# A change to a kernel

A Trainium2 kernel in raw Bass. Each change is traced through the code before it is run; then its result is given, and at the end why.

## The inputs

From the reference program:

~~~python
kernel_name = 'mk_decoder_preln_d1_seqx_r4_8d13db'
~~~

The reference program's inputs, by name, type and shape:

~~~text
x: float32 [1, 2048, 256]
ctx_1024: float32 [1, 1601, 256]
mask_BxS2_ik0: int32 [1, 1601]
L0_attn_Wq: float32 [256, 256]
L0_attn_Wk: float32 [256, 256]
L0_attn_Wv: float32 [256, 256]
L0_xattn_Wq: float32 [256, 256]
L0_xattn_bq: float32 [256]
L0_xattn_Wk: float32 [256, 256]
L0_xattn_bk: float32 [256]
L0_xattn_Wv: float32 [256, 256]
L0_xattn_bv: float32 [256]
L0_ffn_w1: float32 [1024, 256]
L0_ffn_conv_w: float32 [1024, 1, 3]
L0_ffn_conv_b: float32 [1024]
L0_ffn_w2: float32 [256, 1024]
~~~

## The kernel

This version passes the check below. Parts that the changes do not touch are left out, as marked.

~~~python
from contextlib import ExitStack
import numpy as np
import concourse.bass as bass
from concourse import mybir
P = 128
T = 2048
D = 256
TILES = T // P
CH = D // P
S2 = 1601
KT = (S2 + P - 1) // P
LAST = S2 - (KT - 1) * P
H = 16
W = D // H
F = 1024
FT = F // P
BANK = 512
QB = T // BANK
HG = 4
# ... lines 20 to 28 left out
C_ROW = MASK_ROW + 2
ROWS = C_ROW + 2
HALF_ROWS = 64
PAIRS = H // 2
EXPONENT = 0x7F800000
GAIN = 256.0
# ... lines 35 to 40 stand in the diff
I32 = mybir.dt.int32
ALU = mybir.AluOpType
ACT = mybir.ActivationFunctionType
AX = mybir.AxisListType
def keys_in(kt):
    return LAST if kt == KT - 1 else P
class Steps:
    def __init__(self, engine, sem):
        self.engine, self.sem, self.n = engine, sem, 0
# ... lines 50 to 53 left out
    def need(self, n):
        self.engine.wait_ge(self.sem, n)
    def then(self, instruction):
        self.need(self.mark(instruction))
def build(nc, x, ctx_in, mask, wa, wx, bx, w1, w2, cw, cb, cos, sin, out):
    with ExitStack() as whole:
        def sb(stack, name, shape, dt=F32):
            return stack.enter_context(nc.sbuf_tensor(name, shape, dt))
        def ps(stack, name, shape, dt=F32):
            return stack.enter_context(nc.psum_tensor(name, shape, dt))
        def sem(name):
            return whole.enter_context(nc.semaphore(name))
        x_sb = sb(whole, "x_sb", [P, TILES, D])
        ctx_sb = sb(whole, "ctx_sb", [P, KT, D])
        wx_sb = sb(whole, "wx_sb", [P, CH, 3, D])
        bx_sb = sb(whole, "bx_sb", [P, 3, D])
        mask_i = sb(whole, "mask_i", [P, KT], I32)
        ident = sb(whole, "ident", [P, P])
        ident_b = sb(whole, "ident_b", [P, P], BF16)
        ident_h = sb(whole, "ident_h", [P, P], FP16)
        w1q = sb(whole, "w1q", [P, CH, F], BF16)
        w2q = sb(whole, "w2q", [P, FT, D], BF16)
# ... lines 76 to 79 left out
        stats = sb(whole, "stats", [P, TILES, 6])
        meanvar = sb(whole, "meanvar", [P, TILES, 2])
        var_eps = sb(whole, "var_eps", [P, TILES])
        std = sb(whole, "std", [P, TILES])
        rstd = sb(whole, "rstd", [P, TILES])
# ... lines 85 to 90 left out
        v_steps = Steps(nc.vector, dve_own)
        p_steps = Steps(nc.gpsimd, pool_own)
        a_steps = Steps(nc.scalar, act_own)
        PER = TILES // QB
        warm = sb(whole, "warm", [P, 1])
        def preload(function):
            nc.scalar.activation(warm[:], ident[:, 0:1], function)
        def transpose_group(pe, src, bank, c, t0):
            for t in range(PER):
# ... lines 100 to 108 stand in the diff
            with ExitStack() as st:
                normed = sb(st, "normed1", [P, TILES, D])
                normedT = sb(st, "normedT1", [P, CH, T])
                wa_sb = sb(st, "wa_sb", [P, CH, 3, D])
                cos_sb = sb(st, "cos_sb", [P, T])
                sin_sb = sb(st, "sin_sb", [P, T])
                odd_sin = sb(st, "odd_sin", [P, 2, BANK])
# ... lines 116 to 121 stand in the diff
                v_ps = [ps(st, f"v_ps{i}", [P, BANK]) for i in range(2)]
                x_loaded = [sem(f"x_loaded{c}") for c in range(QB)]
                wa_loaded = sem("wa_loaded")
                table_loaded = [sem(f"table_loaded{c}") for c in range(QB)]
                ffn_loaded = sem("ffn_loaded")
                consts = sem("consts")
# ... lines 128 to 130 left out
                tp_full = sem("tp1_full")
                tp_copied = sem("tp1_copied")
                qk_full = sem("qk_full")
                qk_read = sem("qk_read")
                qk_rotated = sem("qk_rotated")
                v_full = sem("v_full")
# ... lines 137 to 142 stand in the diff
                    for c in range(QB):
                        sp.dma_start(x_sb[:, c * PER:(c + 1) * PER, :],
                                     x[c * BANK:(c + 1) * BANK, :].rearrange("(t p) d -> p t d", p=P)).then_inc(x_loaded[c], 16)
                        for table, src in ((cos_sb, cos), (sin_sb, sin)):
                            sp.dma_start(table[:, c * BANK:(c + 1) * BANK], src[:, c * BANK:(c + 1) * BANK]).then_inc(table_loaded[c], 16)
                    sp.dma_start(w1f[:].rearrange("p (c f) -> p c f", c=CH), w1).then_inc(ffn_loaded, 16)
# ... lines 149 to 157 left out
                def _(act):
                    act.dma_start(wa_sb[:], wa).then_inc(wa_loaded, 16)
                    def copy_normedT(tb):
                        for c in range(CH):
                            n = tb * CH + c
                            act.wait_ge(tp_full, n + 1)
                            nc.scalar.activation(normedT[:, c, tb * BANK:(tb + 1) * BANK], tp[n % 2][:], ACT.Copy).then_inc(tp_copied, 1)
                    def norm_root(c):
# ... lines 166 to 175 stand in the diff
                        if tb == 0:
# ... lines 177 to 185 stand in the diff
                    nc.gpsimd.memset(ident_b[:], 0.0).then_inc(consts, 1)
                    nc.gpsimd.memset(ident_h[:], 0.0).then_inc(consts, 1)
                    nc.gpsimd.memset(causal[:], 0.0).then_inc(consts, 1)
                    nc.gpsimd.memset(ones_f[:], 1.0).then_inc(consts, 1)
                    pool.wait_ge(consts, 5)
                    for m in (ident, ident_b, ident_h):
                        nc.gpsimd.affine_select(out=m[:], in_=m[:], compare_op=ALU.not_equal, fill=1.0, base=0,
                                                pattern=[[-1, P]], channel_multiplier=1).then_inc(consts, 1)
# ... lines 194 to 204 stand in the diff
                        dve.wait_ge(x_loaded[c], 16)
                        part = slice(c * PER, (c + 1) * PER)
                        tiles = range(c * PER, (c + 1) * PER)
                        for t in tiles:
                            n = v_steps.mark(nc.vector.bn_stats(stats[:, t, :], x_sb[:, t, :]))
                        v_steps.need(n)
                        for t in tiles:
                            n = v_steps.mark(nc.vector.bn_aggr(meanvar[:, t, :], stats[:, t, :]))
                        v_steps.need(n)
                        nc.vector.tensor_scalar(var_eps[:, part], meanvar[:, part, 1], EPS, None, ALU.add).then_inc(var1, 1)
                        dve.wait_ge(std1, c + 1)
                        v_steps.then(nc.vector.reciprocal(rstd[:, part], std[:, part]))
# ... lines 217 to 243 stand in the diff
                @block.tensor
                def _(pe):
                    pe.wait_ge(consts, 9)
                    def transposes(tb):
                        for c in range(CH):
                            n = tb * CH + c
                            pe.wait_ge(normed1, PER * (tb + 1))
                            if n >= 2:
                                pe.wait_ge(tp_copied, n - 1)
                            transpose_group(pe, normed, tp[n % 2], c, tb * PER).then_inc(tp_full, 1)
                    transposes(0)
                    for tb in range(QB):
                        if 0 < tb and tb + 1 < QB:
                            transposes(tb + 1)
# ... lines 258 to 267 stand in the diff
                                                            normedT[:, c, tb * BANK:(tb + 1) * BANK], start=c == 0, stop=c == CH - 1)
                            last.then_inc(qk_full, 1)
                        if tb == 0:
                            transposes(1)
                        if tb == QB - 1:
                            pe.wait_ge(wabs_ready, 2)
                            pe.wait_ge(tp_copied, CH * QB)
                            nc.tensor.matmul(tp[0][:, 0:2], ones_f[:], wabs[:], start=True, stop=True).then_inc(wsum_ready, 1)
                        for j in range(2):
                            n = 2 * tb + j
                            if n >= 2:
                                pe.wait_ge(v_copied, n - 1)
                            for t in range(2):
                                for c in range(CH):
                                    last = nc.tensor.matmul(v_ps[n % 2][:, t * D:(t + 1) * D], normedT[:, c, (2 * n + t) * P:(2 * n + t + 1) * P],
                                                            wa_sb[:, c, 2, :], start=c == 0, stop=c == CH - 1)
# ... lines 284 to 293 stand in the diff
                tp = [ps(st, f"tp2_{i}", [P, BANK]) for i in range(2)]
                o_ps = [ps(st, f"o2_ps{i}", [P, BANK]) for i in range(2)]
                probs_clear = sem("probs_clear")
                s_full = sem("s_full")
# ... lines 298 to 308 stand in the diff
                through = []
                for i in range(TILES):
# ... lines 311 to 324 stand in the diff
                        if i:
                            pe.wait_ge(probs_ready, i)
                        wide = width(i)
# ... lines 328 to 356 stand in the diff
                        if tiles[0] == 0:
                            pe.wait_ge(probs_ready, i + 1)
# ... lines 359 to 373 stand in the diff
                        act.wait_ge(bias_ready, i + 1)
                        if i < 4:
                            act.wait_ge(probs_clear, i + 1)
                        if i >= 2:
# ... lines 378 to 402 stand in the diff
                        dve.wait_ge(x1_done, i + 1)
                        v_steps.then(nc.vector.bn_stats(stats[:, i, :], x_sb[:, i, :]))
# ... lines 405 to 416 stand in the diff
                    near = 3 * P
                    for cols in (slice(0, near), slice(near, T)):
                        for i in range(2):
                            nc.gpsimd.memset(probs[i][:, cols], 0.0).then_inc(probs_clear, 1)
                    for n, (src, dst) in enumerate(((w1f, w1q), (w2f, w2q))):
                        flat = dst[:].rearrange("p a b -> p (a b)")
                        p_steps.then(nc.gpsimd.tensor_scalar(w_round[:], src[:], wmean_inv[:, n:n + 1], 1.0, ALU.mult, ALU.min))
                        p_steps.then(nc.gpsimd.tensor_scalar(w_round[:], w_round[:], -1.0, ROUND, ALU.max, ALU.add))
                        p_steps.then(nc.gpsimd.tensor_scalar(flat, w_round[:], ROUND, None, ALU.subtract))
        quantiser = Levels(nc, x_sb, stats, meanvar, rstd, std, wmean, [sb(whole, f"level_parts{i}", [P, TILES, D], FP16) for i in range(2)],
                           {name: sb(whole, name, [P, TILES]) for name in ("peak", "raw_peak", "quant", "inverse", "dequant", "step")}, sem, v_steps)
        with ExitStack() as cross:
            key_feats = sb(cross, "key_feats", [P, PAIRS, KT * P], FP16)
            values_sb = sb(cross, "values_sb", [P, KT, H, 2 * W])
            q_all = sb(cross, "q_all", [P, TILES, D])
            q_tok = sb(cross, "q_tok", [P, QT, HG, HALF_ROWS], FP16)
            splits = QuerySplits(nc, q_all, q_tok, sem)
            with ExitStack() as st:
                normed = [sb(st, f"normed2_{i}", [P, PER, D]) for i in range(2)]
                normedT = [sb(st, f"normedT2_{i}", [P, CH, BANK]) for i in range(2)]
                ctxT = sb(st, "ctxT", [P, CH, KT * P])
                bq_scaled = sb(st, "bq_scaled", [P, D])
                ones_f = sb(st, "ones2_f", [P, P])
                wq_square = sb(st, "wq_square", [P, CH, D])
# ... lines 441 to 451 left out
                mask_parts = sb(st, "mask_parts", [P, KT, 2], FP16)
                NFK = 4
                k_f = sb(st, "k_f", [P, KT, D])
                key_tok = [sb(st, f"key_tok{i}", [P, H, HALF_ROWS], FP16) for i in range(NFK)]
                tp = [ps(st, f"tp3_{i}", [P, BANK]) for i in range(2)]
                q_ps = [ps(st, f"q_ps{i}", [P, BANK]) for i in range(2)]
                kv_ps = [ps(st, f"kv_ps{i}", [P, BANK]) for i in range(2)]
                kf_ps = [ps(st, f"kf_ps{i}", [P, PAIRS, P], FP16) for i in range(2)]
# ... lines 460 to 462 left out
                tp_full = sem("tp3_full")
                tp_copied = sem("tp3_copied")
# ... lines 465 to 487 left out
                def copy_ctx(n):
                    a, b = ctx_groups[n // CH]
                    cols = slice(a * P, min(b * P, S2))
                    return ctxT[:, n % CH, cols], tp[n % 2][:, 0:cols.stop - cols.start]
                @block.scalar
                def _(act):
                    act.wait_ge(var2, 1)
                    nc.scalar.activation(std[:], var_eps[:], ACT.Sqrt).then_inc(std2, 1)
                    act.wait_ge(wsum_read, 1)
                    nc.scalar.activation(q_norm[:], wq_sum[:], ACT.Sqrt, scale=float(D)).then_inc(norm_ready, 1)
                    for n in range(NCG):
                        act.wait_ge(tp_full, n + 1)
                        o, s = copy_ctx(n)
                        nc.scalar.activation(o, s, ACT.Copy).then_inc(tp_copied, 1)
                    def copy_normedT(tb):
                        for c in range(CH):
                            n = NCG + tb * CH + c
                            act.wait_ge(tp_full, n + 1)
                            if tb >= 2:
                                act.wait_ge(q_full, 2 * (tb - 1))
                            nc.scalar.activation(normedT[tb % 2][:, c, :], tp[n % 2][:], ACT.Copy).then_inc(tp_copied, 1)
                    def highs(kt):
# ... lines 510 to 512 left out
                        for n in (0, 2):
                            nc.scalar.activation(key_tok[b][0:k, :, n * W:(n + 1) * W], k_f[0:k, kt, :].rearrange("p (h w) -> p h w", h=H),
                                                 ACT.Copy).then_inc(high_ready, 1)
# ... lines 516 to 518 left out
                    nc.scalar.activation(root[:], ratio[:], ACT.Sqrt).then_inc(root_ready, 1)
# ... lines 520 to 525 left out
                    copy_normedT(QB - 1)
# ... lines 527 to 529 left out
                def _(pool):
                    nc.gpsimd.memset(ones_f[:], 1.0).then_inc(ones_ready, 1)
                    nc.gpsimd.memset(k_f[:, KT - 1, :], 0.0).then_inc(tail_clear, 1)
                    p_steps.then(nc.gpsimd.memset(values_sb[:, :, :, W:2 * W], 0.0))
# ... lines 534 to 536 left out
                    p_steps.then(nc.gpsimd.memset(q_tok[:], GAIN))
                    for b in range(NFK):
                        nc.gpsimd.memset(key_tok[b][:, :, C_ROW:ROWS], C_UNIT).then_inc(mask_done, 1)
                    for s in range(KT):
                        k, b = keys_in(s), s % NFK
                        pool.wait_ge(high_ready, 2 * (s + 1))
                        nc.gpsimd.tensor_tensor(key_tok[b][0:k, :, W:2 * W], k_f[0:k, s, :].rearrange("p (h w) -> p h w", h=H),
                                                key_tok[b][0:k, :, 0:W], ALU.subtract).then_inc(low_ready, 1)
# ... lines 545 to 548 left out
                def _(dve):
                    nc.vector.tensor_scalar(var_eps[:], meanvar[:, :, 1], EPS, None, ALU.add).then_inc(var2, 1)
                    dve.wait_ge(wx_loaded, 32)
                    nc.vector.tensor_tensor(wq_square[:], wx_sb[:, :, 0, :], wx_sb[:, :, 0, :], ALU.mult).then_inc(square_ready, 1)
                    v_steps.then(nc.vector.tensor_reduce(bq_peak[:], bx_sb[:, 0, :], AX.X, ALU.max, apply_absolute_value=True))
                    dve.wait_ge(mask_loaded, 16)
                    v_steps.then(nc.vector.tensor_scalar(mask_f[:], mask_i[:], 1.0, 10000.0, ALU.subtract, ALU.mult))
                    v_steps.then(nc.vector.tensor_copy(mask_parts[:, :, 0], mask_f[:]))
                    v_steps.then(nc.vector.tensor_tensor(mask_parts[:, :, 1], mask_f[:], mask_parts[:, :, 0], ALU.subtract))
                    dve.wait_ge(wsum_full, 1)
                    nc.vector.tensor_reduce(wq_sum[:], q_ps[0][:, 0:D], AX.X, ALU.max).then_inc(wsum_read, 1)
                    dve.wait_ge(std2, 1)
                    v_steps.then(nc.vector.reciprocal(rstd[:], std[:]))
                    def floor_power(value):
                        bits = value.bitcast(I32)
# ... lines 564 to 567 left out
                    def norm(tb):
                        if tb >= 2:
                            dve.wait_ge(tp_full, NCG + (tb - 1) * CH)
                        for t in range(PER):
                            tt = tb * PER + t
                            nc.vector.tensor_scalar(normed[tb % 2][:, t, :], x_sb[:, tt, :], meanvar[:, tt, 0:1], rstd[:, tt:tt + 1],
                                                    ALU.subtract, ALU.mult).then_inc(normed2, 1)
                    def queries(tb):
                        for j in range(2):
                            n = 2 * tb + j
                            dve.wait_ge(q_full, n + 1)
                            for t in range(2):
                                nc.vector.scalar_tensor_tensor(q_all[:, 2 * n + t, :], q_ps[n % 2][:, t * D:(t + 1) * D], q_unit[:, 0:1], bq_scaled[:],
                                                               ALU.mult, ALU.add).then_inc(q_ready, 1)
# ... lines 582 to 588 left out
                    for kt in range(KT):
                        k = keys_in(kt)
                        dve.wait_ge(kv_full, kt + 1)
                        nc.vector.tensor_tensor(k_f[0:k, kt, :], kv_ps[kt % 2][0:k, 0:D], bx_sb[0:k, 1, :], ALU.add).then_inc(kv_read, 1)
                        nc.vector.tensor_tensor(values_sb[0:k, kt, :, 0:W], kv_ps[kt % 2][0:k, D:2 * D].rearrange("p (h w) -> p h w", h=H),
                                                bx_sb[0:k, 2, :].rearrange("p (h w) -> p h w", h=H), ALU.add).then_inc(kv_read, 1)
                    dve.wait_ge(kv_read, 2 * KT)
                    v_steps.then(nc.vector.tensor_reduce(k_peak[:], k_f[:].rearrange("p t d -> p (t d)"), AX.X, ALU.max, apply_absolute_value=True))
                    nc.vector.tensor_scalar(k_diag[:], ident[:], k_peak[:, 0:1], None, ALU.mult).then_inc(diag_ready, 1)
# ... lines 598 to 601 left out
                    nc.vector.tensor_scalar(ratio[:], limit[:, 0:1], k_peak[:, 0:1], GAIN / TOP, ALU.mult, ALU.mult).then_inc(ratio_ready, 1)
# ... lines 603 to 608 left out
                    nc.vector.tensor_scalar(k_f[:].rearrange("p t d -> p (t d)"), k_f[:].rearrange("p t d -> p (t d)"), unit[:, 1:2], None, ALU.mult).then_inc(k_scaled, 1)
# ... lines 610 to 637 left out
                def _(pe):
# ... lines 639 to 644 left out
                    for n in range(NCG):
                        a, b = ctx_groups[n // CH]
                        if n >= 2:
                            pe.wait_ge(tp_copied, n - 1)
# ... lines 649 to 652 left out
                        last.then_inc(tp_full, 1)
                    for kt in range(KT):
                        k = keys_in(kt)
                        pe.wait_ge(tp_copied, CH * (kt // 4 + 1))
# ... lines 657 to 662 left out
                    def queries_up(tb):
                        pe.wait_ge(normed2, PER * (tb + 1))
                        for c in range(CH):
                            n = NCG + tb * CH + c
                            pe.wait_ge(tp_copied, n - 1)
                            transpose_group(pe, normed[tb % 2], tp[n % 2], c, 0).then_inc(tp_full, 1)
                    def queries(tb):
                        pe.wait_ge(tp_copied, NCG + CH * (tb + 1))
# ... lines 671 to 695 left out
                    nc.tensor.matmul(kv_ps[0][:, 0:P], ones_f[:], k_diag[:], start=True, stop=True).then_inc(peak_full, 1)
# ... lines 697 to 707 left out
QT = BANK // P
# ... lines 709 to 718 left out
SB = 3
# ... lines 720 to 742 left out
class Ring:
    def __init__(self):
        self.place, self.reads = {}, []
        count = {"max": 0, "feats": 0, "rows": 0, "out": 0}
# ... lines 747 to 772 left out
    def before(self, kind, r, j=0):
        p = self.place[kind, r, j]
        return self.reads[p - MB] if p >= MB else None
class Levels:
    def __init__(self, nc, x_sb, stats, meanvar, rstd, std, wmean, parts, rows, sem, v_steps):
        self.nc, self.x_sb, self.stats, self.meanvar, self.rstd, self.std = nc, x_sb, stats, meanvar, rstd, std
        self.wmean, self.parts, self.rows, self.v_steps = wmean, parts, rows, v_steps
# ... lines 780 to 788 left out
    def variances(self, tiles):
# ... lines 790 to 793 left out
        part = slice(tiles.start, tiles.stop)
        nc.vector.tensor_scalar(self.std[:, part], self.meanvar[:, part, 1], EPS, None, ALU.add).then_inc(self.var_ready, 1)
    def roots(self, act, tiles, count):
        part = slice(tiles.start, tiles.stop)
        act.wait_ge(self.var_ready, count)
        self.nc.scalar.activation(self.std[:, part], self.std[:, part], ACT.Sqrt).then_inc(self.std_ready, 1)
    def scales(self, part, n, ready):
        nc, then = self.nc, self.v_steps.then
# ... lines 802 to 804 left out
        nc.vector.tensor_scalar(self.quant[:, part], inverse[:, part], QMAX, None, ALU.mult).then_inc(ready, 1)
        if n:
            then(nc.vector.tensor_scalar(self.dequant[:, part], peak[:, part], 1.0 / QMAX, self.wmean[:, n:n + 1], ALU.mult, ALU.mult))
    def normalise(self, dve, block, normed):
        nc, v_steps = self.nc, self.v_steps
        part = slice(block * QT, (block + 1) * QT)
# ... lines 811 to 820 left out
        for i in range(QT):
            t = block * QT + i
            nc.vector.tensor_scalar(normed[:, i, :], normed[:, i, :], self.quant[:, t:t + 1], ROUND, ALU.mult, ALU.add).then_inc(self.rounded, 1)
    def finish(self, pool, block, normed):
        nc, step = self.nc, self.rows["step"]
        tiles = slice(block * QT, (block + 1) * QT)
        for i in range(QT):
            t = block * QT + i
            pool.wait_ge(self.rounded, t + 1)
            nc.gpsimd.tensor_scalar(normed[:, i, :], normed[:, i, :], -ROUND, step[:, t:t + 1], ALU.add, ALU.mult).then_inc(self.values_ready, 1)
        pool.wait_ge(self.values_ready, tiles.stop)
        high, low = self.parts
        nc.gpsimd.tensor_copy(high[:, tiles, :], normed[:, 0:QT, :]).then_inc(self.high_ready, 1)
        pool.wait_ge(self.high_ready, block + 1)
        nc.gpsimd.tensor_tensor(low[:, tiles, :], normed[:, 0:QT, :], high[:, tiles, :], ALU.subtract).then_inc(self.levels_ready, 1)
EARLY = QB - 1
EARLY_STEP = OUT_STEP + 1
class QuerySplits:
# ... lines 839 to 843 left out
    def split(self, pool, t0, g, count):
# ... lines 845 to 848 left out
        if count:
            pool.wait_ge(self.tok_used, count)
        nc.gpsimd.tensor_copy(part(0), src).then_inc(self.high_ready, 1)
        nc.gpsimd.tensor_copy(part(1), src).then_inc(self.tok_ready, 1)
        pool.wait_ge(self.high_ready, count + 1)
        nc.gpsimd.tensor_tensor(part(2), src, part(0), ALU.subtract).then_inc(self.tok_ready, 1)
def cross_attention(nc, x_sb, key_feats, values_sb, splits, quantiser, preload, stats, ident, ident_h, sb, ps, sem):
    with ExitStack() as st:
# ... lines 857 to 859 left out
        neg_max = sb(st, "xneg_max", [P, QT * HG])
# ... lines 861 to 865 left out
        total_inv = sb(st, "xtotal_inv", [P, QT, HG])
        normal = sb(st, "normal", [P, QT, HG, W])
        s_ps = [ps(st, f"xs_ps{i}", [P, BANK]) for i in range(SB)]
        m_ps = [ps(st, f"m_ps{i}", [P, BANK]) for i in range(MB)]
        o_ps = ps(st, "xo_ps", [P, BANK])
# ... lines 871 to 903 left out
        def _(pool):
            def finish_max(r):
                pool.wait_ge(neg_ready, r + 1)
                nc.gpsimd.tensor_scalar(shift[:], neg_max[:], 1.0 / C_UNIT, 0.0, ALU.mult, ALU.add).then_inc(shift_ready, 1)
# ... lines 908 to 913 left out
                nc.gpsimd.tensor_tensor(max_tok[:, :, :, 1, :], by_head, max_tok[:, :, :, 0, :], ALU.subtract).then_inc(max_tok_ready, 1)
            def residual(r):
                qb, g = divmod(r, GROUPS)
                view = out_sb[:].rearrange("p (t h w) -> p t h w", t=QT, h=HG)
                pool.wait_ge(total_ready, r + 1)
                pool.wait_ge(out_read, r + 1)
                nc.gpsimd.tensor_tensor(normal[:], view[:, :, :, 0:W], total_inv[:].rearrange("p t (h a) -> p t h a", a=1).to_broadcast([P, QT, HG, W]),
                                        ALU.mult).then_inc(normal_ready, 1)
                pool.wait_ge(normal_ready, r + 1)
                heads = x_sb[:, qb * QT:(qb + 1) * QT, g * HG * W:(g + 1) * HG * W]
                nc.gpsimd.tensor_tensor(heads, heads, normal[:].rearrange("p t h w -> p t (h w)"), ALU.add).then_inc(x2_ready, 1)
# ... lines 925 to 946 left out
        def _(act):
            def feats(r):
                act.wait_ge(feats_full, r + 1)
                bank = m_ps[ring.bank("feats", r)][:].bitcast(FP16)
                nc.scalar.activation(q_feats[r % GROUPS][:], bank.rearrange("p (a n) -> p a n", a=HG // 2), ACT.Copy).then_inc(feats_read, 1)
            def rows(r):
# ... lines 953 to 956 left out
                nc.scalar.activation(max_rows[:], bank[0:2 * HG, 0:BANK], ACT.Copy).then_inc(rows_read, 1)
                act.wait_ge(rows_read, r + 1)
                act.sem_inc(max_rows_ready, 1)
            def copy_out(r):
# ... lines 961 to 963 left out
                nc.scalar.activation(outT[:], o_ps[:], ACT.Copy).then_inc(out_copied, 1)
            def out_rows(r):
# ... lines 966 to 968 left out
                nc.scalar.activation(out_sb[:], m_ps[ring.bank("out", r)][:], ACT.Copy).then_inc(out_read, 1)
# ... lines 970 to 972 left out
            for r in range(ROUNDS):
                for k in range(STEPS):
# ... lines 975 to 977 left out
                    for h in range(HG):
                        act.wait_ge(scores_ready, n * HG + h + 1)
                        nc.scalar.activation(probs[n % 2][0:keys, h, :], score_bank(r, k, h)[0:keys, :], ACT.Exp,
                                             scale=1.0 / GAIN).then_inc(exps_done, 1)
# ... lines 982 to 995 left out
        def _(dve):
            def maxes(js, r):
                for j in js:
# ... lines 999 to 1003 left out
                    if c < WIDE:
                        nc.vector.tensor_reduce(parts[:, t, h, c:c + 1], bank[:], AX.X, ALU.max).then_inc(max_read, 1)
                    else:
                        nc.vector.tensor_reduce(parts[:, :, h, c], bank[:, 0:QT * TAIL].rearrange("p (t n) -> p t n", t=QT), AX.X, ALU.max).then_inc(max_read, 1)
            def finish_max(r):
# ... lines 1009 to 1011 left out
                nc.vector.tensor_reduce(neg_max[:], part_max[r % 2][:].rearrange("p t h c -> p (t h) c"), AX.X, ALU.max, negate=True).then_inc(neg_ready, 1)
            def inverse(r):
# ... lines 1014 to 1017 left out
                nc.vector.reciprocal(total_inv[:], view[:, :, :, W]).then_inc(total_ready, 1)
# ... lines 1019 to 1046 left out
        def _(pe):
# ... lines 1048 to 1098 left out
            def values(r, k, part):
                n, keys, g = r * STEPS + k, keys_in(k), r % GROUPS
                cols = slice(part * BANK // 2, (part + 1) * BANK // 2)
                pe.wait_ge(exps_done, (n + 1) * HG)
                if k == 0 and r:
                    pe.wait_ge(out_copied, r)
                for h in range(HG):
                    last = nc.tensor.matmul(o_ps[h * 32:(h + 1) * 32, cols], values_sb[0:keys, k, g * HG + h, :], probs[n % 2][0:keys, h, cols],
                                            start=k == 0 and part == 0, stop=k == STEPS - 1 and part == 1, tile_position=(0, h * 32), skip_group_check=True)
                if part:
                    last.then_inc(values_done, 1)
# ... lines 1110 to 1149 left out
def feed_forward(nc, x_sb, out, ident, ident_h, w1q, w2q, cw_sb, cb_sb, quantiser, preload, sb, ps, sem, v_steps):
    PER = TILES // QB
    with ExitStack() as st:
# ... lines 1153 to 1201 left out
        def _(pe):
# ... lines 1203 to 1211 left out
            def hidden(i):
# ... lines 1213 to 1218 left out
                for lo in range(0, n, BANK):
                    hi = min(lo + BANK, n)
# ... lines 1221 to 1273 left out
        def _(act):
# ... lines 1275 to 1277 left out
            def centre(i):
# ... lines 1279 to 1282 left out
                nc.scalar.activation(conv[i % NCONV][:, 0:e - a], h_ps[i % 2][:, 1:1 + e - a], ACT.Identity, bias=cb_sb[:, f:f + 1],
                                     scale=cw_scaled[:, 3 * f + 1:3 * f + 2]).then_inc(centre_done, 1)
# ... lines 1285 to 1333 left out
        def _(dve):
# ... lines 1335 to 1360 left out
            def residual(n):
                dve.wait_ge(y_full, n + 1)
                for t in range(2):
                    tile = 2 * n + t
                    nc.vector.scalar_tensor_tensor(x_sb[:, tile, :], y_ps[n % 2][:, t * D:(t + 1) * D], dequant[:, tile:tile + 1],
                                                   x_sb[:, tile, :], ALU.mult, ALU.add).then_inc(y_read, 1)
# ... lines 1367 to 1398 left out
def kernel(**inputs):
# ... lines 1400 to 1409 left out
    bias = np.stack([a["L0_xattn_bq"], a["L0_xattn_bk"], a["L0_xattn_bv"]])
# ... lines 1411 to 1435 left out
~~~

## The check

Each version is built for the chip and then run in the instruction-level simulator with its race detector on. The run must end, and the outputs must be finite and agree with the reference within bounds. A version can fail by a data race, a semaphore race, a deadlock, NaN or inf, wrong values, a read of memory that it has not written, or a refusal by the build. The simulator fills memory that was never written with NaN and refuses most reads of bytes that still belong to an earlier tile.

## Change 1, to the kernel above

~~~diff
--- before.py
+++ after.py
@@ -35,6 +35,9 @@
 TOP = 8192.0
 LEAST = 1e-3
 C_UNIT = 32768.0
+PART_TOP = 32768.0
+PART_LEAST = 1e-12
+PROB_LOG = 14.0 * 0.6931471805599453
 F32 = mybir.dt.float32
 BF16 = mybir.dt.bfloat16
 FP16 = mybir.dt.float16
@@ -100,9 +103,11 @@
                 last = nc.tensor.transpose(bank[:, t * P:(t + 1) * P], src[:, t0 + t, c * P:(c + 1) * P], ident[:])
             return last
         with ExitStack() as attn:
-            qT = sb(attn, "qT", [P, CH, T])
-            kT = sb(attn, "kT", [P, CH, T])
-            v_sb = sb(attn, "v_sb", [P, TILES, D])
+            qk_parts = [[sb(attn, f"{name}T_{part}", [P, CH, T], FP16) for part in ("high", "low")] for name in "qk"]
+            v_parts = [sb(attn, f"v_{part}", [P, TILES, D], FP16) for part in ("high", "low")]
+            part_unit = sb(attn, "part_unit", [P, 3])
+            part_back = sb(attn, "part_back", [P, 3])
+            exp_scale = sb(attn, "exp_scale", [P, 1])
             w1f = sb(attn, "w1f", [P, CH * F])
             w2f = sb(attn, "w2f", [P, FT * D])
             causal = sb(attn, "causal", [P, P + 1], BF16)
@@ -116,6 +121,9 @@
                 odd_cos = sb(st, "odd_cos", [P, 2, BANK])
                 ones_f = sb(st, "ones_f", [P, P])
                 wabs = sb(st, "wabs", [P, 2])
+                turned = [sb(st, f"turned{i}", [P, CH, BANK]) for i in range(2)]
+                wa_square = sb(st, "wa_square", [P, CH, 3, D])
+                wa_norm = sb(st, "wa_norm", [P, 3])
                 tp = [ps(st, f"tp1_{i}", [P, BANK]) for i in range(2)]
                 even_ps = [ps(st, f"even_ps{i}", [P, BANK]) for i in range(2)]
                 odd_ps = [ps(st, f"odd_ps{i}", [P, BANK]) for i in range(2)]
@@ -137,6 +145,14 @@
                 v_copied = sem("v_copied")
                 wabs_ready = sem("wabs_ready")
                 wsum_ready = sem("wsum_ready")
+                squares_ready = sem("wa_squares")
+                norms_full = sem("wa_norms_full")
+                norms_read = sem("wa_norms_read")
+                norm_root_ready = sem("wa_norm_root")
+                units_ready = sem("part_units")
+                qk_high = sem("qk_high")
+                qk_low = sem("qk_low")
+                v_high = sem("v_high")
                 block = st.enter_context(nc.Block())
                 @block.sync
                 def _(sp):
@@ -166,10 +182,18 @@
                         part = slice(c * PER, (c + 1) * PER)
                         act.wait_ge(var1, c + 1)
                         nc.scalar.activation(std[:, part], var_eps[:, part], ACT.Sqrt).then_inc(std1, 1)
+                    def high_qk(n):
+                        cols = slice(n // 2 * BANK, (n // 2 + 1) * BANK)
+                        act.wait_ge(qk_rotated, 2 * (n + 1))
+                        nc.scalar.activation(qk_parts[n % 2][0][:, :, cols], turned[n % 2][:], ACT.Copy,
+                                             scale=part_unit[:, n % 2:n % 2 + 1]).then_inc(qk_high, 1)
                     norm_root(0)
                     copy_normedT(0)
                     norm_root(1)
+                    act.wait_ge(norms_read, 1)
+                    nc.scalar.activation(wa_norm[:], wa_norm[:], ACT.Sqrt, scale=2.0 * D).then_inc(norm_root_ready, 1)
                     norm_root(2)
+                    act.wait_ge(units_ready, 1)
                     for tb in range(QB):
                         if tb + 1 < QB:
                             copy_normedT(tb + 1)
@@ -177,9 +201,10 @@
                             norm_root(3)
                         for j in range(2):
                             n = tb * 2 + j
+                            high_qk(n)
                             act.wait_ge(v_full, n + 1)
-                            nc.scalar.activation(v_sb[:, 2 * n:2 * n + 2, :], v_ps[n % 2][:].rearrange("p (t d) -> p t d", t=2),
-                                                 ACT.Copy).then_inc(v_copied, 1)
+                            nc.scalar.activation(v_parts[0][:, 2 * n:2 * n + 2, :], v_ps[n % 2][:].rearrange("p (t d) -> p t d", t=2),
+                                                 ACT.Copy, scale=part_unit[:, 2:3]).then_inc(v_high, 1)
                 @block.gpsimd
                 def _(pool):
                     nc.gpsimd.memset(ident[:], 0.0).then_inc(consts, 1)
@@ -194,11 +219,10 @@
                     nc.gpsimd.affine_select(out=causal[:], in_=causal[:], compare_op=ALU.is_ge, fill=MASKED, base=1,
                                             pattern=[[-1, P + 1]], channel_multiplier=1).then_inc(consts, 1)
                     for n in range(2 * QB):
-                        dst = (qT, kT)[n % 2]
-                        cols = slice(n // 2 * BANK, (n // 2 + 1) * BANK)
+                        dst = turned[n % 2]
                         pool.wait_ge(qk_read, 4 * (n + 1))
-                        nc.gpsimd.tensor_tensor(dst[:, 0, cols], dst[:, 0, cols], odd_sin[:, n % 2, :], ALU.subtract).then_inc(qk_rotated, 1)
-                        nc.gpsimd.tensor_tensor(dst[:, 1, cols], dst[:, 1, cols], odd_cos[:, n % 2, :], ALU.add).then_inc(qk_rotated, 1)
+                        nc.gpsimd.tensor_tensor(dst[:, 0, :], dst[:, 0, :], odd_sin[:, n % 2, :], ALU.subtract).then_inc(qk_rotated, 1)
+                        nc.gpsimd.tensor_tensor(dst[:, 1, :], dst[:, 1, :], odd_cos[:, n % 2, :], ALU.add).then_inc(qk_rotated, 1)
                 @block.vector
                 def _(dve):
                     def norm(c):
@@ -217,27 +241,61 @@
                         for t in tiles:
                             nc.vector.tensor_scalar(normed[:, t, :], x_sb[:, t, :], meanvar[:, t, 0:1], rstd[:, t:t + 1],
                                                     ALU.subtract, ALU.mult).then_inc(normed1, 1)
+                    def part_units():
+                        dve.wait_ge(norms_full, 1)
+                        nc.vector.tensor_reduce(wa_norm[:, 0:2], even_ps[1][:].rearrange("p (j d) -> p j d", j=2), AX.X, ALU.max)
+                        nc.vector.tensor_reduce(wa_norm[:, 2:3], odd_ps[1][:, 0:D], AX.X, ALU.max).then_inc(norms_read, 1)
+                        dve.wait_ge(norm_root_ready, 1)
+                        v_steps.then(nc.vector.tensor_scalar(wa_norm[:], wa_norm[:], PART_LEAST, None, ALU.max))
+                        v_steps.then(nc.vector.reciprocal(part_unit[:], wa_norm[:]))
+                        v_steps.then(nc.vector.tensor_scalar(part_unit[:], part_unit[:], PART_TOP, None, ALU.mult))
+                        bits = part_unit[:].bitcast(I32)
+                        v_steps.then(nc.vector.tensor_scalar(bits, bits, EXPONENT, None, ALU.bitwise_and))
+                        v_steps.then(nc.vector.reciprocal(part_back[:], part_unit[:]))
+                        nc.vector.tensor_scalar(exp_scale[:], part_back[:, 0:1], part_back[:, 1:2], float(D) ** -0.5, ALU.mult, ALU.mult).then_inc(units_ready, 1)
+                    def low_qk(n):
+                        cols = slice(n // 2 * BANK, (n // 2 + 1) * BANK)
+                        high, low = qk_parts[n % 2]
+                        dve.wait_ge(qk_high, n + 1)
+                        for c in range(CH):
+                            nc.vector.scalar_tensor_tensor(low[:, c, cols], turned[n % 2][:, c, :], part_unit[:, n % 2:n % 2 + 1], high[:, c, cols],
+                                                           ALU.mult, ALU.subtract).then_inc(qk_low, 1)
+                    def low_v(n):
+                        high, low = v_parts
+                        dve.wait_ge(v_high, n + 1)
+                        nc.vector.scalar_tensor_tensor(low[:, 2 * n:2 * n + 2, :].rearrange("p t d -> p (t d)"), v_ps[n % 2][:], part_unit[:, 2:3],
+                                                       high[:, 2 * n:2 * n + 2, :].rearrange("p t d -> p (t d)"), ALU.mult, ALU.subtract).then_inc(v_copied, 1)
                     norm(0)
+                    dve.wait_ge(wa_loaded, 16)
+                    nc.vector.tensor_tensor(wa_square[:], wa_sb[:], wa_sb[:], ALU.mult).then_inc(squares_ready, 1)
                     norm(1)
+                    part_units()
                     norm(2)
+                    dve.wait_ge(units_ready, 1)
                     for n in range(2 * QB):
                         if n == 1:
                             norm(3)
                         if n % 2 == 0:
                             dve.wait_ge(table_loaded[n // 2], 32)
-                        dst = (qT, kT)[n % 2]
+                        dst = turned[n % 2]
                         cols = slice(n // 2 * BANK, (n // 2 + 1) * BANK)
                         if n >= 2:
-                            dve.wait_ge(qk_rotated, 2 * (n - 1))
+                            low_qk(n - 2)
+                            dve.wait_ge(qk_low, CH * (n - 1))
                         dve.wait_ge(qk_full, n + 1)
-                        for o, i, tab in ((dst[:, 0, cols], even_ps, cos_sb), (odd_sin[:, n % 2, :], odd_ps, sin_sb),
-                                          (dst[:, 1, cols], even_ps, sin_sb), (odd_cos[:, n % 2, :], odd_ps, cos_sb)):
+                        for o, i, tab in ((dst[:, 0, :], even_ps, cos_sb), (odd_sin[:, n % 2, :], odd_ps, sin_sb),
+                                          (dst[:, 1, :], even_ps, sin_sb), (odd_cos[:, n % 2, :], odd_ps, cos_sb)):
                             nc.vector.tensor_tensor(o, i[n % 2][:], tab[:, cols], ALU.mult).then_inc(qk_read, 1)
+                        if n >= 2:
+                            low_v(n - 2)
                         if n in (4, 5):
                             if n == 4:
                                 dve.wait_ge(ffn_loaded, 64)
                             nc.vector.tensor_reduce(wabs[:, n - 4:n - 3], (w1f, w2f)[n - 4][:], AX.X, ALU.add,
                                                     apply_absolute_value=True).then_inc(wabs_ready, 1)
+                    for n in range(2 * QB - 2, 2 * QB):
+                        low_qk(n)
+                        low_v(n)
                     dve.wait_ge(wsum_ready, 1)
                     v_steps.then(nc.vector.tensor_scalar(wmean[:], tp[0][:, 0:2], 1.0 / (F * D), TINY, ALU.mult, ALU.max))
                     v_steps.then(nc.vector.reciprocal(wmean_inv[:], wmean[:]))
@@ -258,10 +316,18 @@
                         pe.wait_ge(tp_copied, CH * (tb + 1))
                         if tb == 0:
                             pe.wait_ge(wa_loaded, 16)
+                            pe.wait_ge(squares_ready, 1)
+                            for c in range(CH):
+                                nc.tensor.matmul(even_ps[1][:], ones_f[:], wa_square[:, c, 0:2, :].rearrange("p j d -> p (j d)"), start=c == 0, stop=c == CH - 1)
+                            for c in range(CH):
+                                last = nc.tensor.matmul(odd_ps[1][:, 0:D], ones_f[:], wa_square[:, c, 2, :], start=c == 0, stop=c == CH - 1)
+                            last.then_inc(norms_full, 1)
                         for j in range(2):
                             n = 2 * tb + j
                             if n >= 2:
                                 pe.wait_ge(qk_read, 4 * (n - 1))
+                            elif n:
+                                pe.wait_ge(norms_read, 1)
                             for half, dst in enumerate((even_ps, odd_ps)):
                                 for c in range(CH):
                                     last = nc.tensor.matmul(dst[n % 2][:], wa_sb[:, c, j, half * P:(half + 1) * P],
@@ -284,10 +350,11 @@
                             last.then_inc(v_full, 1)
             with ExitStack() as st:
                 probs = [sb(st, f"probs2_{i}", [P, T]) for i in range(2)]
-                probsT = sb(st, "probsT", [P, 4, BANK])
+                probsT = [sb(st, f"probsT_{part}", [P, 4, BANK], FP16) for part in ("high", "low")]
                 neg_max = sb(st, "neg_max", [P, TILES])
                 bias = sb(st, "bias", [P, TILES])
                 total = sb(st, "total", [P, TILES])
+                total_back = sb(st, "total_back", [P, TILES])
                 total_inv = sb(st, "total_inv", [P, TILES])
                 w_round = sb(st, "w_round", [P, CH * F])
                 s_ps = ps(st, "s_ps", [P, T])
@@ -298,11 +365,11 @@
                 bias_ready = sem("bias_ready")
                 probs_ready = sem("probs_ready")
                 tp_full = sem("tp2_full")
-                tp_copied = [sem("tp2_copied_act"), sem("tp2_copied_dve")]
+                tp_high = sem("tp2_high")
+                tp_low = sem("tp2_low")
                 pv_done = sem("pv_done")
                 x1_done = sem("x1_done")
                 block = st.enter_context(nc.Block())
-                SCALE = float(D) ** -0.5
                 def width(i):
                     return min((i + 1) * P + 1, T)
                 groups = []
@@ -311,14 +378,6 @@
                     tiles = (width(i) + P - 1) // P
                     groups += [(i, range(a, min(a + 4, tiles))) for a in range(0, tiles, 4)]
                     through.append(len(groups))
-                copier, nth = [], []
-                for i in range(TILES):
-                    copier += [(0, 0, 1, 0, 1)[g] for g in range(through[i] - (through[i - 1] if i else 0))]
-                for g in range(len(groups)):
-                    nth.append(copier[:g + 1].count(copier[g]))
-                def own(i, engine):
-                    first = through[i - 1] if i else 0
-                    return [g for g in range(first, through[i]) if copier[g] == engine]
                 @block.tensor
                 def _(pe):
                     def scores(i):
@@ -328,29 +387,33 @@
                         for b in range((wide + BANK - 1) // BANK):
                             cols = slice(b * BANK, min((b + 1) * BANK, wide))
                             lo, hi = max(cols.start, i * P), cols.stop
-                            q = qT[:, :, i * P:(i + 1) * P]
-                            nc.tensor.matmul(s_ps[:, cols], q[:, 0, :], kT[:, 0, cols], start=True, stop=False)
-                            if hi > lo:
-                                nc.tensor.matmul(s_ps[:, lo:hi], ident_b[:], causal[:, lo - i * P:hi - i * P], start=False, stop=False)
-                            last = nc.tensor.matmul(s_ps[:, cols], q[:, 1, :], kT[:, 1, cols], start=False, stop=True)
+                            (q_high, q_low), (k_high, k_low) = qk_parts
+                            for c in range(CH):
+                                q = [part[:, c, i * P:(i + 1) * P] for part in (q_high, q_low)]
+                                nc.tensor.matmul(s_ps[:, cols], q[0], k_high[:, c, cols], start=c == 0, stop=False)
+                                if c == 0 and hi > lo:
+                                    nc.tensor.matmul(s_ps[:, lo:hi], ident_b[:], causal[:, lo - i * P:hi - i * P], start=False, stop=False)
+                                nc.tensor.matmul(s_ps[:, cols], q[0], k_low[:, c, cols], start=False, stop=False)
+                                last = nc.tensor.matmul(s_ps[:, cols], q[1], k_high[:, c, cols], start=False, stop=c == CH - 1)
                         last.then_inc(s_full, 1)
                     def transposes(g):
                         i, tiles = groups[g]
                         if g >= 2:
-                            pe.wait_ge(tp_copied[copier[g - 2]], nth[g - 2])
+                            pe.wait_ge(tp_low, g - 1)
                         for n, j in enumerate(tiles):
                             last = nc.tensor.transpose(tp[g % 2][:, n * P:(n + 1) * P], probs[i % 2][:, j * P:(j + 1) * P], ident[:])
                         last.then_inc(tp_full, 1)
                     def values(g):
                         i, tiles = groups[g]
-                        pe.wait_ge(tp_copied[copier[g]], nth[g])
+                        pe.wait_ge(tp_low, g + 1)
                         if tiles[0] == 0 and i >= 2:
                             pe.wait_ge(x1_done, i - 1)
                         final = g == through[i] - 1
                         for n, j in enumerate(tiles):
                             k = min(P, width(i) - j * P)
-                            last = nc.tensor.matmul(o_ps[i % 2][:, 0:D], probsT[0:k, g % 4, n * P:(n + 1) * P], v_sb[0:k, j, :],
-                                                    start=j == 0, stop=final and n == len(tiles) - 1)
+                            for p, v in ((0, 0), (0, 1), (1, 0)):
+                                last = nc.tensor.matmul(o_ps[i % 2][:, 0:D], probsT[p][0:k, g % 4, n * P:(n + 1) * P], v_parts[v][0:k, j, :],
+                                                        start=j == 0 and (p, v) == (0, 0), stop=final and n == len(tiles) - 1 and p == 1)
                         last.then_inc(pv_done, 1)
                     scores(0)
                     for g, (i, tiles) in enumerate(groups):
@@ -359,15 +422,12 @@
                             if i + 1 < TILES:
                                 scores(i + 1)
                         transposes(g)
-                        if g:
-                            values(g - 1)
-                    values(len(groups) - 1)
-                def copy_group(engine, copy, g):
-                    engine.wait_ge(tp_full, g + 1)
-                    if g >= 4:
-                        engine.wait_ge(pv_done, g - 3)
-                    n = len(groups[g][1]) * P
-                    copy(probsT[:, g % 4, 0:n], tp[g % 2][:, 0:n]).then_inc(tp_copied[copier[g]], 1)
+                        if g >= 2:
+                            values(g - 2)
+                    for g in range(len(groups) - 2, len(groups)):
+                        values(g)
+                def groups_of(i):
+                    return range(through[i - 1] if i else 0, through[i])
                 @block.scalar
                 def _(act):
                     def exps(i):
@@ -378,25 +438,36 @@
                             act.wait_ge(tp_full, through[i - 2])
                         wide = width(i)
                         nc.scalar.activation(probs[i % 2][:, 0:wide], s_ps[:, 0:wide], ACT.Exp, bias=bias[:, i:i + 1],
-                                             scale=SCALE, accum_out=total[:, i:i + 1]).then_inc(probs_ready, 1)
+                                             scale=exp_scale[:, 0:1], accum_out=total[:, i:i + 1]).then_inc(probs_ready, 1)
+                    def high(g):
+                        act.wait_ge(tp_full, g + 1)
+                        if g >= 4:
+                            act.wait_ge(pv_done, g - 3)
+                        n = len(groups[g][1]) * P
+                        nc.scalar.activation(probsT[0][:, g % 4, 0:n], tp[g % 2][:, 0:n], ACT.Copy).then_inc(tp_high, 1)
                     preload(ACT.Exp)
                     exps(0)
                     for i in range(TILES):
-                        for n, g in enumerate(own(i, 0) + [None] * 2):
-                            if n == 2 and i + 1 < TILES:
+                        mine = groups_of(i)
+                        for g in mine:
+                            if g == max(mine.stop - 2, mine.start) and i + 1 < TILES:
                                 exps(i + 1)
-                            if g is not None:
-                                copy_group(act, lambda o, s: nc.scalar.activation(o, s, ACT.Copy), g)
+                            high(g)
                     preload(ACT.Sqrt)
                 @block.vector
                 def _(dve):
                     def row_max(i):
                         dve.wait_ge(s_full, i + 1)
                         v_steps.then(nc.vector.tensor_reduce(neg_max[:, i:i + 1], s_ps[:, 0:width(i)], AX.X, ALU.max, negate=True))
-                        nc.vector.tensor_scalar(bias[:, i:i + 1], neg_max[:, i:i + 1], SCALE, None, ALU.mult).then_inc(bias_ready, 1)
+                        nc.vector.tensor_scalar(bias[:, i:i + 1], neg_max[:, i:i + 1], exp_scale[:, 0:1], PROB_LOG, ALU.mult, ALU.add).then_inc(bias_ready, 1)
+                    def low(g):
+                        dve.wait_ge(tp_high, g + 1)
+                        n = len(groups[g][1]) * P
+                        nc.vector.tensor_tensor(probsT[1][:, g % 4, 0:n], tp[g % 2][:, 0:n], probsT[0][:, g % 4, 0:n], ALU.subtract).then_inc(tp_low, 1)
                     def residual(i):
                         dve.wait_ge(probs_ready, i + 1)
-                        v_steps.then(nc.vector.reciprocal(total_inv[:, i:i + 1], total[:, i:i + 1]))
+                        v_steps.then(nc.vector.reciprocal(total_back[:, i:i + 1], total[:, i:i + 1]))
+                        v_steps.then(nc.vector.tensor_scalar(total_inv[:, i:i + 1], total_back[:, i:i + 1], part_back[:, 2:3], None, ALU.mult))
                         dve.wait_ge(pv_done, through[i])
                         nc.vector.scalar_tensor_tensor(x_sb[:, i, :], o_ps[i % 2][:, 0:D], total_inv[:, i:i + 1], x_sb[:, i, :],
                                                        ALU.mult, ALU.add).then_inc(x1_done, 1)
@@ -405,12 +476,13 @@
                         nc.vector.bn_aggr(meanvar[:, i, :], stats[:, i, :])
                     row_max(0)
                     for i in range(TILES):
-                        if i + 1 < TILES:
-                            row_max(i + 1)
-                        if i:
-                            residual(i - 1)
-                        for g in own(i, 1):
-                            copy_group(dve, nc.vector.tensor_copy, g)
+                        mine = groups_of(i)
+                        for g in mine:
+                            if g == mine.start and i + 1 < TILES:
+                                row_max(i + 1)
+                            low(g)
+                            if i and g == min(mine.start + 1, mine.stop - 1):
+                                residual(i - 1)
                     residual(TILES - 1)
                 @block.gpsimd
                 def _(pool):
~~~

### Trace

1. The diff, in order.
   - Constants: adds `PART_TOP`, `PART_LEAST`, `PROB_LOG`.
   - Attention buffers: `qT`, `kT` and `v_sb` become FP16 high and low pairs; `part_unit`, `part_back` and `exp_scale` are added.
   - Phase 1 buffers: adds `turned[2]`, `wa_square`, `wa_norm` and eight semaphores.
   - ACT: adds `high_qk`, a root of `wa_norm`, and a scaled copy into `v_parts[0]`.
   - Pool: rotates `turned` in place of `qT`/`kT`.
   - DVE: adds squares, `part_units`, `low_qk`, `low_v`.
   - PE: adds norm matmuls into `even_ps[1]`, `odd_ps[1]`.
   - Phase 2: `probsT` is a pair, `tp_copied` becomes `tp_high`/`tp_low`, three-product matmuls, lag of two groups, rewritten ACT and DVE loops.

2. Space. `qT`+`kT`+`v_sb` were 16+16+16 KiB; the pairs are 4×8+2×8 = 48 KiB. Phase 1 adds `turned` 8 KiB and `wa_square` 6 KiB. The printed large buffers come to about 188 KiB against about 208 KiB usable. `probsT` stays 8 KiB. PSUM in phase 1 is still eight banks, and in phase 2 4+2+2.

3. Start of phase 1: can it lock? DVE runs `norm(0)`, squares, `norm(1)`, `part_units`.
   - PE needs `tp_copied` 2, which ACT's `copy_normedT(0)` gives, then `squares_ready` 1, already issued after `norm(0)`; it raises `norms_full`.
   - ACT does `norm_root(1)` before waiting `norms_read`, so `norm(1)` can end.
   - DVE raises `norms_read`, ACT the root, DVE `units_ready`. ACT's `norm_root(2)` needs `var1` 3 from `norm(2)`, which follows `part_units`.

   No cycle.

4. Norm banks. PE's n=0 uses `even_ps[0]`/`odd_ps[0]`; n=1 waits `norms_read` 1 before overwriting bank 1; n=2 waits `qk_read` 4. Could the first reduction, which carries no increment, still be reading `even_ps[1]` or writing `wa_norm[:, 0:2]` when the second raises `norms_read`? The second is behind it on the same queue. The Trainium skill's PSUM page calls the Vector queue strict FIFO and says engine-attached increments fire on completion; its Vector page says the next op does not start until the pipe empties, though a next op that is not held starts earlier, and warns that this alone is no fence for a same-engine read. The consumers here are ACT and PE, released by the later instruction's completion, so ordering holds, with a small residual doubt about how the detector treats it. DVE rereads `wa_norm` only after ACT's root.

5. The q/k loop.
   - n=0: DVE writes `turned[0]`, `qk_read` 4; Pool raises `qk_rotated` to 2; `high_qk(0)` waits 2 and raises `qk_high` 1.
   - n=1: `norm(3)` needs `std1` 4, which ACT gives after `copy_normedT(1)`, whose `tp_full` 4 comes from PE `transposes(1)`, free after `norms_read`.
   - n=2: `low_qk(0)` waits `qk_high` 1, raises `qk_low` to 2; the wait `CH * (n - 1)` is 2. Thus Pool, ACT and DVE are all finished with `turned[0]` before it is rewritten.
   - n=7: `low_qk(5)`, `qk_low` 12 = 2×6. After the loop, n=6,7 get their lows.

   The removed `qk_rotated` wait is covered through `qk_high`.

6. The v path. PE v n=2 waits `v_copied` 1, raised by `low_v(0)` at DVE n=2 after its q/k reads. `low_v` itself waits `v_high`, so ACT's and DVE's reads of `v_ps` are ordered and PE comes after both. PE has already issued q/k n=2 by then, and ACT reaches v n=0 after `high_qk(0)`. Last trips: v n=6 needs `v_copied` 5 from `low_v(4)` at DVE n=6; `wabs_ready` 2 is raised at n=5. This drains without a cycle.

7. Operands. `low_v` has one PSUM input and writes FP16 to SBUF; `low` in phase 2 likewise. ACT scales are `[P,1]` pointers, which the Trainium skill's ScalarE page allows; whether the builder objects with `ACT.Copy` is not stated. The `bits` mask is an int32 bitwise operation, which passes raw bits. `exp_scale` mixes one pointer scalar and an immediate. All legal as printed.

8. Arithmetic. The bound sqrt(2·D·max column square) covers the normalised row and the rotation, so |part| ≤ 32768 fits FP16. `exp_scale` = 1/(uq·uk·16); the bias uses the same factor plus 14·ln 2, so probabilities peak at 16384. `total` carries that factor too and cancels it; `part_back[:, 2:3]` removes v's unit. Does the mask still dominate? Scores now grow by uq·uk while `causal` keeps `MASKED`; its value lies in left-out lines, so this stays open.

9. Phase 2 counters. Rows 0,1,2 have 2,3,4 tiles, one group each; row 3 has 5 tiles, two groups; row 15 has four.
   - `transposes(g)` waits `tp_low` g−1, so group g−2 has left `tp[g%2]`.
   - `high(g)` waits `pv_done` g−3, so group g−4 has left slot g%4; `low(g)` follows `tp_high` g+1 and inherits that.
   - `values(g)` waits `tp_low` g+1, by which both parts exist.

   Transposes write whole tiles; the unfilled columns rely on the unchanged `probs_clear` memsets.

10. Phase 2 deadlock. ACT i=0 runs `exps(1)` before `high(0)`: needs `bias_ready` 2, from `row_max(1)`, issued before `low(0)`, fed by `scores(1)`, which PE issues before `transposes(0)`. DVE i=1 does `low(1)`, then `residual(0)` waiting `pv_done` 1, from `values(0)` at PE g=2. PE g=2 needs `probs_ready` 3: `exps(2)` needs `row_max(2)`, already issued. Row 3 (g=3,4): `residual(2)` comes after `low(4)`, and `values(2)` runs at g=4 after `transposes(4)`, needing `x1_done` 1 from `residual(0)`. Row 15: the last two `values` run after the loop, then `residual(15)`. No cycle appears.

11. Carry-over. `part_back` and `exp_scale` are written in phase 1 before `units_ready`, awaited by ACT and DVE. `total_back` is written just before its read, with `v_steps.then` between.

12. Forecast: no certain fault was found. The riskiest new access is the reuse of `turned`, closed by `dve.wait_ge(qk_low, CH * (n - 1))`. The remaining doubts are the unseen `MASKED` size, the uncounted reduction and builder taste for a pointer scale with `Copy`. A pass is expected.

Verdict before the run: it passes the check (chance of passing: 70 in 100).

### Result

The version passed the check. It also gave the right result on a Trainium2 chip.

## Why change 1 passed

A near version deadlocked:

~~~text
DeadlockException: Deadlock detected!
simulate(): machine quiescent with 64 timeline(s) still parked — deadlock:
  core 0 I-156: parked on SemWait { wait: SyncWait { sync_type: semaphore, id: 123, ant_name: Some("qk_read"), wait_mode: sem_ge_imm, wait_value: Some(4), wait_reg: None }, receive_overhead_ns: 35 }
  core 0 I-215: parked on SemWait { wait: SyncWait { sync_type: semaphore, id: 118, ant_name: Some("std1_ready"), wait_mode: sem_ge_imm, wait_value: Some(2), wait_reg: None }, receive_overhead_ns: 7 }
[cut]
~~~

From that version to this one (the hunks that bear on the fault; 2 others are left out):

~~~diff
--- before.py
+++ after.py
@@ -190,7 +190,7 @@
                     norm_root(0)
                     copy_normedT(0)
+                    norm_root(1)
                     act.wait_ge(norms_read, 1)
                     nc.scalar.activation(wa_norm[:], wa_norm[:], ACT.Sqrt, scale=2.0 * D).then_inc(norm_root_ready, 1)
-                    norm_root(1)
                     norm_root(2)
                     act.wait_ge(units_ready, 1)
~~~

The place most easily broken is ACT's preamble, where `norms_read` must not be awaited before the root that lets DVE reach the instruction raising it. DVE issues `norm(0)`, the squares, `norm(1)`, then `part_units()`, whose second reduction raises `norms_read`. Inside `norm(1)` stands `dve.wait_ge(std1, c + 1)`, a wait for 2. Only `norm_root(1)` on ACT supplies the second increment.

This version puts `norm_root(1)` before `act.wait_ge(norms_read, 1)`, so `norm(1)` ends and `part_units()` starts. `norm_root(2)` may follow the wait, because `norm(2)` stands after `part_units()`.

The near version had `norm_root(1)` after the wait. ACT waited for DVE's `norms_read`, while DVE waited in `norm(1)` for ACT. I-215, parked on `std1_ready` for 2, matches that DVE wait. I-156, parked on `qk_read` for 4, is likely Pool at n=0, starved downstream. The ACT wait falls in the cut part or among lines not shown.

The rule comes from the code: each engine issues in program order, and a wait blocks everything behind it. The two other hunks are not printed and were not run apart from this one; the cycle above needs only the order on ACT and on DVE.

The trace in hindsight. Step 3 decided the case: it set "ACT does `norm_root(1)` before waiting `norms_read`" against DVE's order, which is the order the near version violated. The trace's counts recompute: `var1` 3 from `norm(2)`, `std1` 4 for `norm(3)`, `qk_low` 12 at n=7, 2, 3, 4 and 5 tiles for rows 0 to 3, and four groups for row 15.

The result settles, for the runs made, the open doubts about `MASKED`, the pointer scale with `ACT.Copy`, and the first reduction without its own increment. The `MASKED` doubt in step 8 and the space total in step 2 rested partly on left-out lines.

To carry over. When a new cross-engine handshake is placed in an existing preamble, list for each wait every instruction the other engine must pass before raising it, and check that the waiting engine has already issued what those instructions need.
